# A change to a kernel

A Trainium2 kernel in Tile for eight cores. Each change is traced through the code before it is run; then its result is given, and at the end why.

## The inputs

The reference program's inputs, by name, type and shape, before any split over the cores:

~~~text
x: bfloat16 [64, 256, 128]
adj: bfloat16 [256, 256]
L0_gnn_w3_w: bfloat16 [128, 256]
L0_gnn_w3_b: bfloat16 [128]
L0_gnn_u3_w: bfloat16 [128, 128]
L0_gnn_u3_b: bfloat16 [128]
L0_gnn_w4_w: bfloat16 [128, 256]
L0_gnn_w4_b: bfloat16 [128]
L0_gnn_w5_w: bfloat16 [128, 256]
L0_gnn_w5_b: bfloat16 [128]
L0_gnn_u5_w: bfloat16 [128, 128]
L0_gnn_u5_b: bfloat16 [128]
L1_gnn_Theta1: bfloat16 [640, 128]
L1_gnn_bias: bfloat16 [128]
L2_gnn_weight: bfloat16 [128, 128]
L2_gnn_bias: bfloat16 [128]
L3_gnn_b_lin: bfloat16 [256]
L3_gnn_a: bfloat16 [256]
~~~

## The kernel

This version passes the check below. Parts that the changes do not touch are left out, as marked.

~~~python
import concourse.tile as tile
from concourse import mybir
AL = mybir.AluOpType
AF = mybir.ActivationFunctionType
BF = mybir.dt.bfloat16
F32 = mybir.dt.float32
I32 = mybir.dt.int32
AX = mybir.AxisListType
GROUPS = [[0],[1],[2],[3],[4,5],[6,7]]
class Buf:
    def __init__(self, kind, owner=None):
        self.kind, self.owner = kind, owner
        self.slot = self.t = None
        self.writers, self.readers, self.open = [], [], False
class Op:
    def __init__(self, eng, cost, fn, reads, writes, prio, after=()):
        self.eng, self.cost, self.fn, self.prio, self.mode = eng, cost, fn, prio, "full"
        self.bufs = list(dict.fromkeys(list(reads) + list(writes)))
        deps = list(after)
        for b in reads:
            deps += b.writers
        for b in writes:
            deps += b.writers + b.readers
        for b in reads:
            b.readers.append(self)
        for b in writes:
            b.writers.append(self)
        self.deps = list(dict.fromkeys(d for d in deps if d is not self))
        self.end = None
        self.group = int(prio) - 10 if 10.0 <= prio < 20.0 else None
class Ext:
    eng = "ext"
    def __init__(self, end):
        self.end = end
SLACK = 0.1
LAT = {"ext": 0.0, "PE": 0.2, "ACT": 0.17, "DVE": 0.16, "Pool": 0.17, "DMA": 1.1}
class Sched:
    def __init__(self):
        self.slots, self.free = {}, {}
        self.t = dict.fromkeys(["PE", "ACT", "DVE", "Pool", "DMA"], 0.0)
        self.pending, self.order, self.held = [], [], {}
        self.sources = []
        self.started = False
        self.crit = 10.0
        self.chain_slots, self.chaining = [], False
        self.mode = "full"
    def op(self, eng, cost, fn, reads=(), writes=(), prio=10.0, after=()):
        o = Op(eng, cost, fn, reads, writes, prio, after)
        self.pending.append(o)
        return o
    def can_alloc(self, b):
        n = len(self.free[b.kind])
        if b.kind == "P" and b.owner is not None:
            lead = b.owner == min((o.group for o in self.pending if o.group is not None), default=None)
            return n >= ((1 if lead else 2) if self.held.get(b.owner) else (2 if lead else 4))
        return n >= 1
    def ready(self, o):
        r = 0.0
        for d in o.deps:
            if d.end is None:
                return None
            r = max(r, d.end + (0.0 if d.eng == o.eng != "Pool" else LAT[d.eng] + (SLACK if self.started else 0.0)))
        for b in o.bufs:
            if b.slot is None:
                if not self.can_alloc(b):
                    return None
                r = max(r, min(self.free[b.kind])[0])
        return r
    def place(self, o, eng, start):
        for b in o.bufs:
            if b.slot is None:
                fr = self.free[b.kind]
                pick = min(fr)
# ... lines 74 to 84 left out
        self.t[eng] = o.end
        self.order.append(o)
        if o in self.pending:
            self.pending.remove(o)
        for b in o.bufs:
            self.maybe_release(b)
    def maybe_release(self, b):
        users = b.writers + b.readers
        if b.slot is None or b.open or any(u.end is None for u in users) or getattr(b, "done", False):
            return
        b.done = True
        when = max(u.end + LAT[u.eng] for u in users)
        if self.chaining and b.kind == "P" and b.slot >= 4:
            self.chain_slots.append(when)
        else:
            self.free[b.kind].append((when, b.slot))
        if b.kind == "P":
            self.held[b.owner] -= 1
    def run(self):
        while True:
            best = None
            for o in self.pending:
                r = self.ready(o)
                if r is None:
                    continue
                if isinstance(o.eng, tuple):
                    engs = o.eng[:1] if self.started else o.eng
                else:
                    engs = (o.eng,)
                eng = min(engs, key=lambda e: max(r, self.t[e]) + (o.cost[e] if isinstance(o.cost, dict) else o.cost)
                          + (0.4 if e == "ACT" and o.prio != self.crit and len(engs) > 1 else 0.0))
                s = max(r, self.t[eng])
                pr = o.prio
                if eng == "PE" and o.group is not None and self.started:
                    pr = 3.0 + 0.1 * o.group
                key = (round(s, 3), pr)
                if best is None or key < best[0]:
                    best = (key, o, eng, s)
            for src in self.sources:
                got = src(self)
                if got is not None:
                    s, eng, make = got
                    key = (round(s, 3), 4.0 if eng == "PE" else 1000.0)
                    if best is None or key < best[0]:
                        best = (key, make, eng, s)
            if best is None:
                break
            key, o, eng, s = best
            if not self.started and isinstance(o, Op) and o.prio != self.crit:
                c = o.cost[eng] if isinstance(o.cost, dict) else o.cost
                for q in self.pending:
                    if q.prio == self.crit and (q.eng == eng or (isinstance(q.eng, tuple) and q.eng[0] == eng)):
                        r = self.ready(q)
                        if r is not None and r < s + c - 0.1:
                            o, s = q, max(r, self.t[eng])
                            break
            if not isinstance(o, Op):
                o = o()
            self.place(o, eng, s)
        assert not self.pending, [(o.eng, o.prio) for o in self.pending[:10]]
    def emit(self):
        for o in self.order:
            if o.fn is not None:
                o.fn(o.eng)
def ca(n, ptr=0, src=61):
    return (src + n) / 1200 + 0.093 * ptr
def cd(n):
    return (66 + n) / 960
def cm(n):
    return n / 1950
def input_shard_spec():
    return {"x": (("core_a", "core_b", "hbm"), None, None)}
def kernel(tc, ins, outs):
    nc = tc.nc
    out = outs[0]
    NB = 8
    group_of = {b: (g, i) for g, bs in enumerate(GROUPS) for i, b in enumerate(bs)}
    S = Sched()
    with (
        tc.sbuf_pool(name="const", bufs=1) as cp,
        tc.sbuf_pool(name="state", bufs=1) as sp,
        tc.psum_pool(name="pp", bufs=1) as pp,
    ):
        for kind, n, cols, dt in [("R", 9, 4096, BF), ("A", 5, 2048, BF), ("T", 30, 512, BF), ("D", 2, 1024, BF), ("U", 4, 512, F32), ("C", 16, 8, F32), ("O", 8, 256, BF)]:
            S.slots[kind] = [sp.tile([128, cols], dt, name=f"{kind}{i}") for i in range(n)]
            S.free[kind] = [(0.0, i) for i in range(n)]
        S.slots["P"] = [pp.tile([128, 512], F32, name=f"bank{i}") for i in range(8)]
        chain = S.slots["P"][4:]
        S.free["P"] = [(0.0, i) for i in range(8)]
        every = [sp.tile([128, 8, 2, 128], BF, name=f"every{b}") for b in range(NB)]
        xv = ins["x"][:, :, :].rearrange("b (k p) d -> p b k d", p=128)
        arrive, n_load = {}, 0
        def load(key, dst, src, dur=0.2):
            nonlocal n_load
            nc.sync.dma_start(out=dst, in_=src)
            arrive[key] = Ext(max(2.3, 2.3 + 0.37 * n_load + dur))
            n_load += 1
        xN = [sp.tile([128, len(bs), 2, 128], BF, name=f"xN{g}") for g, bs in enumerate(GROUPS)]
        adjN = cp.tile([128, 2, 256], BF, name="adjN")
        adjE = cp.tile([128, 2, 256], BF, name="adjE")
        wraw = cp.tile([128, 8, 128], BF, name="wraw")
        bias_raw = cp.tile([128, 11], BF, name="bias_raw")
        theta = cp.tile([128, 5, 128], BF, name="theta")
        w2l = cp.tile([128, 128], BF, name="w2l")
        b2row = cp.tile([128, 128], BF, name="b2row")
        blrow = cp.tile([128, 256], BF, name="blrow")
        def load_x(g):
            load(f"x{g}", xN[g][:], xv[:, GROUPS[g][0]:GROUPS[g][-1] + 1])
        def load_w(nm):
            src = ins[f"L0_gnn_{nm}_w"][:, :]
            if nm[0] == "w":
                i = int(nm[1]) - 3
                load(nm, wraw[:, 2 * i:2 * i + 2, :], src.rearrange("o (s d) -> o s d", s=2))
            else:
                load(nm, wraw[:, 6 if nm == "u3" else 7, :], src)
        def load_b(i, nm):
            load(nm, bias_raw[:, i:i + 1], ins[nm][:].rearrange("(p o) -> p o", o=1))
        def row(ap, n):
            return ap.rearrange("(o d) -> o d", o=1).broadcast_to([128, n])
        load_x(0)
        load("adjN", adjN[:], ins["adj"][:, :].rearrange("(t p) w -> p t w", p=128))
        for nm in ["w4", "u3", "w3", "w5", "u5"]:
            load_w(nm)
        for i, nm in enumerate(["L0_gnn_w3_b", "L0_gnn_u3_b", "L0_gnn_w4_b", "L0_gnn_w5_b", "L0_gnn_u5_b"]):
            load_b(i, nm)
        for g in range(1, len(GROUPS)):
            load_x(g)
        load("theta", theta[:], ins["L1_gnn_Theta1"][:, :].rearrange("(s f) o -> f s o", f=128))
        load_b(5, "L1_gnn_bias")
        load_b(6, "L2_gnn_bias")
        load("w2l", w2l[:], ins["L2_gnn_weight"][:, :])
        load("b2row", b2row[:], row(ins["L2_gnn_bias"][:], 128))
        load("bl", bias_raw[:, 7:9], ins["L3_gnn_b_lin"][:].rearrange("(h p) -> p h", p=128))
        load("a", bias_raw[:, 9:11], ins["L3_gnn_a"][:].rearrange("(h p) -> p h", p=128))
        load("adjE", adjE[:], ins["adj"][:, :].rearrange("(p k) w -> p k w", k=2))
        load("blrow", blrow[:], row(ins["L3_gnn_b_lin"][:], 256))
        ident = cp.tile([128, 128], BF, name="ident")
        cent = cp.tile([128, 128], BF, name="cent")
        id125 = cp.tile([128, 128], BF, name="id125")
        idhalf = cp.tile([128, 128], BF, name="idhalf")
        meanm = cp.tile([128, 128], BF, name="meanm")
        onesm = cp.tile([128, 128], BF, name="onesm")
        halfm = cp.tile([128, 128], BF, name="halfm")
        mhalf = cp.tile([128, 4], F32, name="mhalf")
        def diag(t, base, fill):
            nc.gpsimd.memset(t[:], base)
            nc.gpsimd.affine_select(out=t[:], in_=t[:], compare_op=AL.not_equal, fill=fill,
                                    base=0, pattern=[[-1, 128]], channel_multiplier=1)
        diag(ident, 0.0, 1.0)
        diag(cent, -1.0 / 128, 1.0 - 1.0 / 128)
        nc.vector.memset(meanm[:], 1.0 / 128)
        nc.vector.memset(mhalf[:], -0.5)
        diag(idhalf, 0.0, 0.5)
        nidhalf = cp.tile([128, 128], BF, name="nidhalf")
        diag(nidhalf, 0.0, -0.5)
        diag(id125, 0.0, 1.25)
        nc.gpsimd.memset(onesm[:], 1.0)
        nc.gpsimd.memset(halfm[:], 0.5)
        SEL = cp.tile([128, 16, 2], BF, name="SEL")
        DEL = cp.tile([128, 16, 2], BF, name="DEL")
        for r in range(4):
            nc.gpsimd.tensor_copy(SEL[32 * r:32 * r + 32].rearrange("p m k -> p (m k)"), ident[32 * r:32 * r + 32, 32 * r:32 * r + 32])
        nc.gpsimd.tensor_copy(DEL[:, 0:1], SEL[:, 0:1])
        nc.gpsimd.tensor_tensor(DEL[:, 1:16], SEL[:, 1:16], SEL[:, 0:15], AL.subtract)
        bias = cp.tile([128, 11], F32, name="bias")
        bz = cp.tile([128, 3], F32, name="bz")
        nbl = cp.tile([128, 2], F32, name="nbl")
        b1 = bias[:, 5:6]
        b2 = bias[:, 6:7]
        Z = cp.tile([128, 2, 63], BF, name="Z")
        nc.gpsimd.memset(Z[:], 0.0)
        L = cp.tile([128, 2, 128], BF, name="L")
        nc.gpsimd.memset(L[:], 0.25)
        adjT = cp.tile([128, 2, 256], BF, name="adjT")
        wT = cp.tile([128, 5, 128], BF, name="wT")
        th = cp.tile([128, 3, 128], BF, name="th")
        tht = cp.tile([128, 128], F32, name="tht")
        consts = Ext(3.0)
        arr = lambda *k: [consts] + [arrive[x] for x in k]
        ready = {}
        def f_adjT(p):
            for s in range(2):
                for t in range(2):
                    nc.tensor.matmul(p.t[:, t * 256 + s * 128:t * 256 + (s + 1) * 128], adjN[:, s, t * 128:(t + 1) * 128], ident[:], start=True, stop=True, skip_group_check=True)
        def setup_adjT():
            p = Buf("P")
            S.op("PE", cm(512), lambda e: f_adjT(p), [], [p], 9.0, arr("adjN"))
            ready["adjT"] = [S.op("DVE", cd(512), lambda e: nc.vector.tensor_copy(adjT[:].rearrange("p t n -> p (t n)"), p.t[:]), [p], [], 9.0)]
        def setup_w(key, dst, parts):
            p = Buf("P")
            def fn(e):
                for i, (srcs, idm) in enumerate(parts):
                    for j, x in enumerate(srcs):
                        nc.tensor.matmul(p.t[:, i * 128:(i + 1) * 128], wraw[:, x, :], idm[:], start=j == 0, stop=j == len(srcs) - 1, skip_group_check=True)
            n = len(parts) * 128
            S.op("PE", cm(2 * n), fn, [], [p], 10.05, arr(*key))
            o = S.op("DVE", cd(n), lambda e: nc.vector.tensor_copy(dst, p.t[:, 0:n].rearrange("p (a b) -> p a b", b=128)), [p], [], 10.05)
            for k in key:
                ready[k] = [o]
        def f_bias0(e):
            nc.vector.tensor_copy(bias[:, 0:5], bias_raw[:, 0:5])
            nc.vector.tensor_tensor(bz[:, 0:1], bias[:, 0:1], bias[:, 1:2], AL.add)
            nc.vector.tensor_tensor(bz[:, 1:2], bias[:, 2:3], bias[:, 1:2], AL.add)
            nc.vector.tensor_tensor(bz[:, 2:3], bias[:, 3:4], bias[:, 4:5], AL.add)
            nc.vector.tensor_scalar(bz[:, 0:2], bz[:, 0:2], 0.5, None, AL.mult)
        def f_bias1(e):
            nc.vector.tensor_copy(bias[:, 5:11], bias_raw[:, 5:11])
            nc.vector.tensor_scalar(nbl[:], bias[:, 7:9], -1.0, None, AL.mult)
            for h in range(2):
                nc.vector.tensor_copy(Z[:, h, 31:32], bias_raw[:, 9 + h:10 + h])
                nc.vector.tensor_scalar(L[:, h, :], L[:, h, :], bias[:, 9 + h:10 + h], None, AL.mult)
        def f_th(e):
            nc.gpsimd.tensor_tensor(th[:, 1, :], theta[:, 1, :], theta[:, 3, :], AL.add)
            nc.gpsimd.tensor_tensor(tht[:], theta[:, 2, :], theta[:, 4, :], AL.add)
            nc.gpsimd.tensor_tensor(th[:, 0, :], theta[:, 0, :], tht[:], AL.subtract)
            nc.gpsimd.tensor_tensor(th[:, 2, :], tht[:], tht[:], AL.add)
        setup_adjT()
        setup_w(("w4", "u3"), wT[:, 1:4:2, :], [((2, 3), ident), ((6,), ident)])
        setup_w(("w3",), wT[:, 0:1, :], [((0, 1), ident)])
        setup_w(("w5", "u5"), wT[:, 2:5:2, :], [((4, 5), ident), ((7,), idhalf)])
        ready["bz"] = [S.op("DVE", 0.37, f_bias0, [], [], 10.05, arr("L0_gnn_w3_b", "L0_gnn_u3_b", "L0_gnn_w4_b", "L0_gnn_w5_b", "L0_gnn_u5_b"))]
        ready["bias"] = [S.op("DVE", 0.7, f_bias1, [], [], 10.06, arr("L1_gnn_bias", "L2_gnn_bias", "bl", "a"))]
        ready["th"] = [S.op("Pool", 1.55, f_th, [], [], 10.06, arr("theta"))]
        T_ = lambda: Buf("T")
        C_ = lambda: Buf("C")
        xF, h4T, h4N = {}, {}, {}
        def mmseq(ps, terms):
            for i, (lhsT, rhs) in enumerate(terms):
                nc.tensor.matmul(ps, lhsT, rhs, start=i == 0, stop=i == len(terms) - 1, skip_group_check=True)
        def front(g):
            GB = len(GROUPS[g])
            T, Q = GB * 256, GB * 2
            pr = 10.0 + g
            qs = [slice(q * 128, (q + 1) * 128) for q in range(Q)]
            P_ = lambda: Buf("P", owner=g)
            def nb(b, q):
                return b.t[:, q * 128:(q + 1) * 128]
            def pe(cols, fn, reads, dst, needs=()):
                S.op("PE", cm(cols), lambda e: fn(), reads, [dst], pr, [o for k in needs for o in ready.get(k) or [arrive[k]]])
            def gemm(terms, needs=()):
                p = P_()
                if g > 1:
                    pe(T * len(terms), lambda: mmseq(p.t[:, 0:T], [(w, x.t[:, 0:T]) for w, x in terms]), [x for _, x in terms], p, needs)
                    return p
                for i, (w, x) in enumerate(terms):
                    pe(T, lambda i=i, w=w, x=x: nc.tensor.matmul(p.t[:, 0:T], w, x.t[:, 0:T], start=i == 0, stop=i == len(terms) - 1, skip_group_check=True), [x], p, needs)
                return p
            def perq(terms, reads, p=None):
                p = p or P_()
                def fn():
                    for q in range(Q):
                        mmseq(p.t[:, qs[q]], [f(q) for f in terms])
                def one(i, f):
                    for q in range(Q):
                        lhsT, rhs = f(q)
                        nc.tensor.matmul(p.t[:, qs[q]], lhsT, rhs, start=i == 0 and q == 0, stop=i == len(terms) - 1, skip_group_check=True)
                if len(reads) == len(terms) and g <= 1:
                    for i, f in enumerate(terms):
                        pe(T, lambda i=i, f=f: one(i, f), [reads[i]], p)
                else:
                    pe(T * len(terms), fn, reads, p)
                return p
            def evac(p, dst=None, fast=True):
                dst = dst or T_()
                def fn(e):
                    (nc.scalar.copy if e == "ACT" else nc.vector.tensor_copy)(dst.t[:, 0:T], p.t[:, 0:T])
                S.op(("ACT", "DVE"), {"ACT": ca(T), "DVE": cd(T)}, fn, [p], [dst], pr)
                return dst
            def act(p, func, bias=None, scale=1.0, needs=()):
                dst = T_()
                kw = {} if bias is None else {"bias": bias}
                S.op("ACT", ca(T, bias is not None), lambda e: nc.scalar.activation(dst.t[:, 0:T], p.t[:, 0:T], func, scale=scale, **kw), [p], [dst], pr, [o for k in needs for o in ready[k]])
                return dst
            def tt(a, b, op, pool=False):
                dst = T_()
                eng = "Pool" if pool else "DVE"
                S.op(eng, 0.08 + T / 600 if pool else cd(T / 2), lambda e: (nc.gpsimd if pool else nc.vector).tensor_tensor(dst.t[:, 0:T], a.t[:, 0:T], b.t[:, 0:T], op), [a, b], [dst], pr)
                return dst
            def rsqrt(sq, col, fl, op, vp):
                def fn():
                    for q in range(Q):
                        nc.tensor.matmul(vp.t[:, q:q + 1], sq.t[:, qs[q]], col, start=True, stop=True, skip_group_check=True)
                pe(60 * Q, fn, [sq], vp)
                v, rs = C_(), C_()
                S.op("DVE", 0.075, lambda e: nc.vector.tensor_scalar(v.t[:, 0:Q], vp.t[:, 0:Q], fl, None, op), [vp], [v], pr)
                S.op("Pool", 0.32 + 0.165 * Q, lambda e: nc.gpsimd.tensor_tensor(rs.t[:, 0:Q], v.t[:, 0:Q], mhalf[:, 0:Q], AL.pow), [v], [rs], pr)
                return rs
            def q3(ap):
                return ap.rearrange("p (q d) -> p q d", d=128)
            def scaled(x, rs, func):
                dst = T_()
                op0, v = (AL.max, 0.0) if func == AF.Relu else (AL.mult, 1.0)
                def fn(e):
                    if e == "DVE":
                        nc.vector.scalar_tensor_tensor(q3(dst.t[:, 0:T]), q3(x.t[:, 0:T]), v, rs.t[:, 0:Q].unsqueeze(2).broadcast_to([128, Q, 128]), op0, AL.mult)
                        return
                    for q in range(Q):
                        nc.scalar.activation(nb(dst, q), x.t[:, qs[q]], func, scale=rs.t[:, q:q + 1])
                S.op(("ACT", "DVE"), {"ACT": Q * ca(128, 1), "DVE": cd(T)}, fn, [x, rs], [dst], pr)
                return dst
            def layernorm(xs):
                xc = gemm([(cent[:], x) for x in xs])
                sq = act(xc, AF.Square)
                xn = perq([lambda q, x=x: (x.t[:, qs[q]], cent[:]) for x in xs], xs)
                rs = rsqrt(sq, meanm[:, 0:1], 1e-5, AL.add, xc)
                dn = scaled(xn, rs, AF.Relu)
                p = perq([lambda q: (nb(dn, q), ident[:])], [dn])
                return evac(p), dn
            def agg(hN, A):
                p = P_()
                def fn():
                    for b in range(GB):
                        mmseq(p.t[:, b * 256:(b + 1) * 256], [(nb(hN, 2 * b + t), A[:, t, :]) for t in range(2)])
                pe(2 * T, fn, [hN], p, ["adjT"])
                return p
            p = P_()
            def xt():
                for q in range(Q):
                    nc.tensor.matmul(p.t[:, qs[q]], xN[g][:, q // 2, q % 2, :], ident[:], start=True, stop=True, skip_group_check=True)
            pe(T, xt, [], p, [f"x{g}"])
            xT = evac(p)
            hT, hN = layernorm([xT])
            for step in range(5):
                mT = evac(agg(hN, adjT))
                r = act(gemm([(wT[:, 3, :], hT), (wT[:, 1, :], mT)], ["w4"]), AF.Tanh, bz[:, 1:2], 0.5, ["bz"])
                z = act(gemm([(wT[:, 3, :], hT), (wT[:, 0, :], mT)], ["w3"]), AF.Tanh, bz[:, 0:1], 0.5)
                rh = tt(r, hT, AL.mult)
                hv = act(gemm([(wT[:, 2, :], mT), (wT[:, 4, :], hT), (wT[:, 4, :], rh)], ["w5"]), AF.Tanh, bz[:, 2:3])
                if g > 99:
                    parts = [hT, hv, tt(tt(hv, hT, AL.subtract), z, AL.mult)]
                    if step < 4:
                        hT = evac(gemm([(idhalf[:], x) for x in parts]))
                        hN = evac(perq([lambda q, x=hT: (nb(x, q), ident[:])], [hT]))
                    else:
                        xT = evac(gemm([(ident[:], xT)] + [(idhalf[:], x) for x in parts]))
                    continue
                zh = tt(z, hT, AL.mult, pool=g > 0)
                zv = tt(z, hv, AL.mult)
                parts = [(hT, idhalf), (zh, nidhalf), (hv, idhalf), (zv, idhalf)]
                if step < 4:
                    hN = evac(perq([lambda q, x=x, i=i: (x.t[:, qs[q]], i[:]) for x, i in parts], [x for x, _ in parts]))
                    hT = evac(gemm([(i[:], x) for x, i in parts]))
                else:
                    xT = evac(gemm([(ident[:], xT)] + [(i[:], x) for x, i in parts]))
            h, hn = layernorm([xT])
            m = agg(hn, adjN)
            m2 = P_()
            def nat_agg(hn=hn):
                for b in range(GB):
                    for k in range(2):
                        mmseq(m2.t[:, (2 * b + k) * 128:(2 * b + k + 1) * 128],
                              [(adjN[:, t, k * 128:(k + 1) * 128], nb(hn, 2 * b + t)) for t in range(2)])
            pe(2 * T, nat_agg, [hn], m2)
            x1n = evac(m2)
            x1 = evac(m)
            x2 = evac(agg(x1n, adjN))
            o1 = act(gemm([(th[:, 0, :], h), (th[:, 1, :], x1), (th[:, 2, :], x2)], ["th"]), AF.Relu, b1, needs=["bias"])
            h, hn = layernorm([xT, o1])
            y = evac(agg(hn, adjT))
            ps = gemm([(w2l[:], h), (w2l[:], y)], ["w2l", "b2row", "adjE", "blrow"])
            sq = act(ps, AF.Square, b2)
            yn = perq([lambda q: (meanm[:], b2row[:]), lambda q: (nb(h, q), w2l[:]), lambda q: (nb(y, q), w2l[:])], [h, y])
            rs = rsqrt(sq, onesm[:, 0:1], 1e-24, AL.max, ps)
            yb = scaled(yn, rs, AF.Identity)
            px = perq([lambda q, x=xT: (ident[:], nb(x, q)), lambda q: (ident[:], nb(o1, q)), lambda q: (nb(yb, q), ident[:])], [xT, o1, yb])
            xF[g] = evac(px)
            h4T[g], h4N[g] = layernorm([xF[g]])
            for b_ in (xF[g], h4T[g], h4N[g]):
                b_.open = True
        class Batch:
            def __init__(self, b):
                self.b, self.left, self.units, self.prepped, self.closed = b, 64, [], False, False
                self.g, self.bl = group_of[b]
                self.m_of, self.n_red = {}, 0
            def prep(self):
                g, bl = self.g, self.bl
                pr = 1.0 + self.b * 0.1
                ups, sp_ = Buf("P"), Buf("P")
                self.sp = sp_
                hT = h4T[g]
                def lin(dst, t):
                    hb = hT.t[:, bl * 256:(bl + 1) * 256]
                    for h in range(2):
                        nc.tensor.matmul(dst.t[:, h * 256:(h + 1) * 256], adjT[:, t, h * 128:(h + 1) * 128], hb, start=True, stop=True, skip_group_check=True)
                S.op("PE", cm(512), lambda e: lin(ups, 0), [hT], [ups], pr)
                S.op("PE", cm(512), lambda e: lin(sp_, 1), [hT], [sp_], pr)
                self.nu, self.sd, self.uN = Buf("T"), Buf("D"), Buf("T" if self.chain else "U")
                self.keep = (self.nu, self.sd, self.uN) + (() if self.chain else (sp_,))
                def uv(h):
                    return ups.t[:, h * 256:(h + 1) * 256].rearrange("p (g m k) -> p g m k", k=2, g=4)
                def f_nu(h, sign):
                    lo, hi = (0, 2 * self.split[h][0]) if sign > 0 else (2 * self.split[h][0], 32 - self.split[h][2])
                    if hi > lo:
                        nv = self.nuv(h).rearrange("p m g k -> p g m k")
                        nc.scalar.activation(nv[:, :, lo:hi], uv(h)[:, :, lo:hi], AF.Identity,
                                             bias=(bias[:, 7 + h:8 + h] if sign > 0 else nbl[:, h:h + 1]), scale=float(sign))
                def f_uf(h):
                    lo = 32 - self.split[h][2]
                    if lo < 32:
                        nc.scalar.activation(self.ufv(h)[:, :, lo:32], uv(h)[:, :, lo:32], AF.Identity, bias=bias[:, 7 + h:8 + h])
                for h in range(2):
                    S.op("ACT", 0.24, lambda e, h=h: f_nu(h, 1), [ups], [self.nu], pr)
                    S.op("ACT", 0.24, lambda e, h=h: f_nu(h, -1), [ups], [self.nu], pr)
                    S.op("ACT", ca(512), lambda e, h=h: nc.scalar.copy(
                        self.sdv(h), sp_.t[:, h * 256:(h + 1) * 256].unsqueeze(2).broadcast_to([128, 256, 2])), [sp_], [self.sd], pr)
                if self.chain:
                    up = Buf("P")
                    def f_un(e):
                        for t in range(2):
                            nc.tensor.matmul(up.t[:, t * 256:(t + 1) * 256], hT.t[:, bl * 256 + t * 128:bl * 256 + (t + 1) * 128], adjT[:, 0, :], start=True, stop=False, skip_group_check=True)
                            nc.tensor.matmul(up.t[:, t * 256:(t + 1) * 256], meanm[:], blrow[:], start=False, stop=True, skip_group_check=True)
                    S.op("PE", cm(1024), f_un, [hT], [up], pr)
                    S.op("ACT", ca(512), lambda e: nc.scalar.copy(self.uN.t[:], up.t[:]), [up], [self.uN], pr)
                else:
                    for h in range(2):
# ... lines 500 to 504 left out
                def einit():
                    Ef = self.E.t[:]
                    nc.tensor.matmul(Ef, id125[:], adjE[:].rearrange("p k j -> p j k"), start=True, stop=False, skip_group_check=True)
                    for h in range(2):
                        nc.tensor.matmul(Ef, L[:, h, :], self.sd.t[:, h * 512:(h + 1) * 512], start=False, stop=False, skip_group_check=True)
                S.op("PE", cm(1536), lambda e: einit(), [self.sd], [self.E], pr)
                self.prepped = True
            def nuv(self, h):
                return self.nu.t[:, h * 256:(h + 1) * 256].rearrange("p (m g k) -> p m g k", m=32, g=4)
            def ufv(self, h):
                return self.uN.t[:, h * 256:(h + 1) * 256].rearrange("p (g m k) -> p g m k", m=32, g=4)
            def sdv(self, h):
                return self.sd.t[:, h * 512:(h + 1) * 512].rearrange("p (j k) -> p j k", k=2)
            def reduce(self, h, m, R):
                self.n_red += 1
                for gg in range(4):
                    nc.tensor.matmul(self.E.t[32 * gg:32 * gg + 32, :], Z[:, h, 31 - m:63 - m], R[gg],
                                     start=False, stop=self.n_red == 64, skip_group_check=True, tile_position=(0, 32 * gg))
            def take(self, kind, n):
                u = (kind, len([k for k, _ in self.units if k == kind]))
                self.units.append(u)
                self.left -= n
                if self.left == 0:
                    for x in self.keep:
                        x.open = False
                        closing.append(x)
                    self.assign()
                    self.post()
                return u
            def assign(self):
                n = {k: len([1 for q, _ in self.units if q == k]) for k in ("dma", "dve", "act")}
                na = n["act"] // 2
                _, d, a = min((abs(2 * d - n["dma"]) + (8 * (na - a) if self.chain else abs(2 * a - na)), d, a) for d in range(n["dma"] + 1) for a in range(na + 1)
                              if 0 <= 16 - d - a <= n["dve"])
                self.split = [(d, 16 - d - a, 2 * a), (n["dma"] - d, n["dve"] - (16 - d - a), n["act"] - 2 * a)]
                pos = {"dma": [], "dve": [], "act": []}
                for h in range(2):
                    D, V, A = self.split[h]
                    pos["dma"].append([(h, 2 * i) for i in range(D)])
                    pos["dve"].append([(h, 2 * D + 2 * i) for i in range(V)])
                    pos["act"].append([(h, 2 * D + 2 * V + i) for i in range(A)])
                for k, (p0, p1) in pos.items():
                    for i, hm in enumerate(p0 + p1):
                        self.m_of[(k, i)] = hm
            def red2(self, u, R):
                for mm_ in range(2):
                    def fn(e, mm_=mm_):
                        h, m = self.m_of[u]
                        self.reduce(h, m + mm_, [R.t[:, (mm_ * 4 + gg) * 512:(mm_ * 4 + gg + 1) * 512] for gg in range(4)])
                    o = S.op("PE", 0.26, fn, [R], [], 5.0, after=self.E.writers[:1])
                    o.mode = "col"
                    o.bufs.append(self.E)
                    self.E.writers.append(o)
            def dma_unit(self):
                R = Buf("R")
                R.open = True
                u = ("dma", len([k for k, _ in self.units if k == "dma"]))
                def f_copy(e):
                    h, m = self.m_of[u]
                    nc.gpsimd.tensor_copy(R.t[:].bitcast(I32).rearrange("p (a j) -> p a j", a=8),
                                          self.nuv(h)[:, m:m + 2].rearrange("p m g k -> p (m g k)").bitcast(I32).unsqueeze(2).broadcast_to([128, 8, 256]))
                def f_dma(e):
                    h, m = self.m_of[u]
                    nc.gpsimd.dma_start(out=R.t[:].rearrange("p (a x) -> p a x", a=8),
                                        in_=self.sd.t[:, h * 512:(h + 1) * 512].unsqueeze(1).broadcast_to([128, 8, 512]), accum_op=AL.add)
                first = S.op("Pool", 1.83, f_copy, [self.nu], [R], 900.0)
                S.pending.remove(first)
                S.op("Pool", 0.9, f_dma, [], [R], 20.0)
                S.op("DMA", 2.91, None, [self.sd], [R], 20.0)
                rl = S.op("DVE", 1.14, lambda e: nc.vector.tensor_scalar(R.t[:], R.t[:], 0.0, None, AL.max), [], [R], 20.0)
                self.red2(u, R)
                R.open = False
                inflight.append(rl)
                self.take("dma", 2)
                return first
            def dve_unit(self):
                R = Buf("R")
                R.open = True
                u = ("dve", len([k for k, _ in self.units if k == "dve"]))
                def f(e):
                    h, m = self.m_of[u]
                    nc.vector.tensor_tensor(R.t[:].rearrange("p (a j k) -> p a j k", a=8, k=2), self.sdv(h).unsqueeze(1).broadcast_to([128, 8, 256, 2]),
                                            self.nuv(h)[:, m:m + 2].rearrange("p m g k -> p (m g) k").unsqueeze(2).broadcast_to([128, 8, 256, 2]), AL.max)
                first = S.op("DVE", 2.2, f, [self.nu, self.sd], [R], 900.0)
# ... lines 589 to 593 left out
            def ptr_unit(self):
                R = Buf("A")
                R.open = True
                u = ("act", len([k for k, _ in self.units if k == "act"]))
                def f(gg, k):
                    h, m = self.m_of[u]
                    nc.scalar.activation(R.t[:].rearrange("p (g j k) -> p g j k", g=4, k=2)[:, gg, :, k], self.sp.t[:, h * 256:(h + 1) * 256],
                                         AF.Relu, bias=self.ufv(h)[:, gg, m, k:k + 1])
                ops = [S.op("ACT", 0.36, lambda e, gg=gg, k=k: f(gg, k), [self.sp, self.uN], [R], 30.0) for gg in range(4) for k in range(2)]
                def fr(e):
                    h, m = self.m_of[u]
                    self.reduce(h, m, [R.t[:, gg * 512:(gg + 1) * 512] for gg in range(4)])
# ... lines 606 to 614 left out
            def act_unit(self):
                R = Buf("A")
# ... lines 617 to 620 left out
                def f_chain(half):
# ... lines 622 to 629 left out
                    W = SEL if begin else DEL
# ... lines 631 to 636 left out
                for half in range(2):
                    C = chain_buf[half]
# ... lines 639 to 646 left out
                def fr(e):
                    h, m = self.m_of[u]
                    self.reduce(h, m, [R.t[:, gg * 512:(gg + 1) * 512] for gg in range(4)])
# ... lines 650 to 658 left out
            def post(self):
# ... lines 660 to 663 left out
                O = Buf("O")
# ... lines 665 to 668 left out
                def f_send(e):
                    Ov = k2(O.t[:])
                    cc.remote_dma_broadcast_einops(every[b][:], Ov, remote_sem=cc.sems[b], repeat="R p k d -> S p R k d")
                    cc.wait_inc(cc.sems[b], 16, acquire=[every[b][:]])
                    ov = out[:, :, :].rearrange("(r b) (p k) d -> b p r (k d)", b=NB, k=2)
                    nc.sync.dma_start(out=ov[b], in_=every[b][:].rearrange("p r k d -> p r (k d)"))
# ... lines 675 to 677 left out
            def tail_whole(self, E, Ev, O):
                g, bl, pr = self.g, self.bl, 0.0
                mx, nmx, sm, rc = C_(), C_(), C_(), C_()
                S.op("DVE", 0.6, lambda e: nc.vector.tensor_reduce(mx.t[:, 0:2], E.t[:].rearrange("p (j k) -> p k j", k=2), AX.X, AL.max), [E], [mx], pr)
                S.op("DVE", 0.075, lambda e: nc.vector.tensor_scalar(nmx.t[:, 0:2], mx.t[:, 0:2], -0.8, None, AL.mult), [mx], [nmx], pr)
                P = Buf("T")
# ... lines 684 to 689 left out
                def f_pt(e):
                    for jb in range(2):
                        for k in range(2):
                            nc.tensor.matmul(ptp.t[:, (2 * jb + k) * 128:(2 * jb + k + 1) * 128], P.t[:, k * 256 + jb * 128:k * 256 + (jb + 1) * 128], idhalf[:],
                                             start=True, stop=True, skip_group_check=True)
                S.op("PE", cm(512), f_pt, [P], [ptp], pr)
                S.op("ACT", ca(512), lambda e: nc.scalar.copy(PT.t[:], ptp.t[:]), [ptp], [PT], pr)
                def f_o(e):
                    for k in range(2):
                        mmseq(opx.t[:, 256 + k * 128:256 + (k + 1) * 128], [
                            (xF[g].t[:, bl * 256:(bl + 1) * 256].rearrange("p (n k) -> p k n", k=2)[:, k], ident[:]), (meanm[:], halfm[:])])
                        mmseq(opx.t[:, k * 128:(k + 1) * 128], [
                            (PT.t[:, (2 * jb + k) * 128:(2 * jb + k + 1) * 128], h4N[g].t[:, (2 * bl + jb) * 128:(2 * bl + jb + 1) * 128]) for jb in range(2)])
# ... lines 703 to 707 left out
                S.op("DVE", 0.34, lambda e: nc.vector.scalar_tensor_tensor(O.t[:], tn.t[:, 0:256], 0.5, opx.t[:, 256:512], AL.mult, AL.add), [tn, opx], [O], pr)
            def tail_split(self, E, Ev, O):
# ... lines 710 to 712 left out
                def f_res(e, k):
                    mmseq(opx[k].t[:, 128:256], [(xF[g].t[:, bl * 256:(bl + 1) * 256].rearrange("p (n k) -> p k n", k=2)[:, k], ident[:]), (meanm[:], halfm[:])])
                def f_pt(e, k):
                    for jb in range(2):
                        nc.tensor.matmul(ptp[k].t[:, jb * 128:(jb + 1) * 128], P[k].t[:, jb * 128:(jb + 1) * 128], idhalf[:], start=True, stop=True, skip_group_check=True)
                def f_cp(e, k):
                    (nc.scalar.copy if e == "ACT" else nc.vector.tensor_copy)(PT[k].t[:, 0:256], ptp[k].t[:, 0:256])
                def f_o(e, k):
                    mmseq(opx[k].t[:, 0:128], [(PT[k].t[:, jb * 128:(jb + 1) * 128], h4N[g].t[:, (2 * bl + jb) * 128:(2 * bl + jb + 1) * 128]) for jb in range(2)])
                def f_exp(e, k):
                    nc.scalar.activation(P[k].t[:, 0:256], Ev()[:, :, k], AF.Exp, bias=nmx[k].t[:, 0:1], scale=0.8, accum_out=sm[k].t[:, 0:1])
                def f_tanh(e, k):
                    nc.scalar.activation(tn[k].t[:, 0:128], opx[k].t[:, 0:128], AF.Tanh, scale=rc[k].t[:, 0:1])
                def f_out(e, k):
                    nc.vector.scalar_tensor_tensor(O.t[:, k * 128:(k + 1) * 128], tn[k].t[:, 0:128], 0.5, opx[k].t[:, 128:256], AL.mult, AL.add)
                def each(eng, cost, fn, reads, writes):
                    for k in range(2):
                        S.op(eng(k) if callable(eng) else eng, cost, lambda e, k=k: fn(e, k), [x[k] if isinstance(x, list) else x for x in reads], [x[k] if isinstance(x, list) else x for x in writes], pr + 0.01 * k)
                for k in range(2):
                    S.op("DVE", 0.33, lambda e, k=k: nc.vector.tensor_reduce(mx[k].t[:, 0:1], Ev()[:, :, k], AX.X, AL.max), [E], [mx[k]], pr)
                    S.op("DVE", 0.07, lambda e, k=k: nc.vector.tensor_scalar(nmx[k].t[:, 0:1], mx[k].t[:, 0:1], -0.8, None, AL.mult), [mx[k]], [nmx[k]], pr)
# ... lines 734 to 749 left out
        def current(least=0):
            for B in batches:
                if B.left > least:
                    return B
            return None
        def next_prep(S):
            B = next((B for B in batches if not B.prepped), None)
# ... lines 757 to 769 left out
        def unit_source(eng):
            def src(S):
# ... lines 772 to 774 left out
                B = current(14 if eng == "Pool" else 0)
# ... lines 776 to 781 left out
                if eng == "PE":
# ... lines 783 to 788 left out
                    C = chain_buf[0]
# ... lines 790 to 808 left out
        def last_act(B):
            odd = len([1 for k, _ in B.units if k == "act"]) % 2
            return B.left < (1 if odd else 2)
        S.sources = [unit_source(e) for e in ("DVE", "ACT", "PE", "Pool")]
        S.batches = batches
        S.run()
        ET = mybir.EngineType
# ... lines 816 to 819 left out
~~~

## The check

Each version is built for the chip and then run in the instruction-level simulator with its race detector on. The run must end, and the outputs must be finite and agree with the reference within bounds. A version can fail by a data race, a semaphore race, a deadlock, NaN or inf, wrong values, a read of memory that it has not written, or a refusal by the build. The simulator fills memory that was never written with NaN and refuses most reads of bytes that still belong to an earlier tile. Tile gives a tile its slot at its first write; tiles of one tag take their slots in the order in which the code first writes them, while other ready work may be reordered; a deadlock over slots is found when the kernel is built. The race detector takes semaphore waits and drains, with what follows from them, as order. Queue order serves between TensorE's matmuls and transposes, except in the row-tile case below; on another engine it does not order a compute instruction's write after an earlier compute instruction's read, whatever the distance. It also counts as data races, when nothing orders them, two engines on one PSUM bank and 32-partition quadrant, reads included; two matmuls from different row tiles of one tiling mode into one bank and quadrant; and two Pool instructions in which different Q7 cores both read or both write the same 16 partitions, the cores being counted from each operand's start partition. A wait on an engine's compute instruction covers its earlier compute instructions. Most reads of SBUF or PSUM bytes last written under another tensor's name are refused, padding included.

## Change 1, to the kernel above

~~~diff
--- before.py
+++ after.py
@@ -7,6 +7,8 @@
 I32 = mybir.dt.int32
 AX = mybir.AxisListType
 GROUPS = [[0],[1],[2],[3],[4,5],[6,7]]
+FUSED = {0}
+STATS = {0}
 class Buf:
     def __init__(self, kind, owner=None):
         self.kind, self.owner = kind, owner
@@ -135,7 +137,7 @@
                 for q in self.pending:
                     if q.prio == self.crit and (q.eng == eng or (isinstance(q.eng, tuple) and q.eng[0] == eng)):
                         r = self.ready(q)
-                        if r is not None and r < s + c - 0.1:
+                        if r is not None and r < s + c - 0.2:
                             o, s = q, max(r, self.t[eng])
                             break
             if not isinstance(o, Op):
@@ -257,6 +259,7 @@
         nc.gpsimd.memset(L[:], 0.25)
         adjT = cp.tile([128, 2, 256], BF, name="adjT")
         wT = cp.tile([128, 5, 128], BF, name="wT")
+        wH = cp.tile([128, 4, 128], BF, name="wH")
         th = cp.tile([128, 3, 128], BF, name="th")
         tht = cp.tile([128, 128], F32, name="tht")
         consts = Ext(3.0)
@@ -304,6 +307,9 @@
         setup_w(("w5", "u5"), wT[:, 2:5:2, :], [((4, 5), ident), ((7,), idhalf)])
         ready["bz"] = [S.op("DVE", 0.37, f_bias0, [], [], 10.05, arr("L0_gnn_w3_b", "L0_gnn_u3_b", "L0_gnn_w4_b", "L0_gnn_w5_b", "L0_gnn_u5_b"))]
         ready["bias"] = [S.op("DVE", 0.7, f_bias1, [], [], 10.06, arr("L1_gnn_bias", "L2_gnn_bias", "bl", "a"))]
+        for i, k in enumerate(("w3", "w4", "w5", "u3")):
+            S.op("Pool", 0.3, lambda e, i=i: nc.gpsimd.tensor_scalar(wH[:, i, :], wT[:, i, :], 0.5, None, AL.mult), [], [], 10.05, ready[k])
+            ready[k] = [S.pending[-1]] + ready[k]
         ready["th"] = [S.op("Pool", 1.55, f_th, [], [], 10.06, arr("theta"))]
         T_ = lambda: Buf("T")
         C_ = lambda: Buf("C")
@@ -344,11 +350,11 @@
                 else:
                     pe(T * len(terms), fn, reads, p)
                 return p
-            def evac(p, dst=None, fast=True):
+            def evac(p, dst=None, n=T):
                 dst = dst or T_()
                 def fn(e):
-                    (nc.scalar.copy if e == "ACT" else nc.vector.tensor_copy)(dst.t[:, 0:T], p.t[:, 0:T])
-                S.op(("ACT", "DVE"), {"ACT": ca(T), "DVE": cd(T)}, fn, [p], [dst], pr)
+                    (nc.scalar.copy if e == "ACT" else nc.vector.tensor_copy)(dst.t[:, 0:n], p.t[:, 0:n])
+                S.op(("ACT", "DVE"), {"ACT": ca(n), "DVE": cd(n)}, fn, [p], [dst], pr)
                 return dst
             def act(p, func, bias=None, scale=1.0, needs=()):
                 dst = T_()
@@ -382,7 +388,22 @@
                         nc.scalar.activation(nb(dst, q), x.t[:, qs[q]], func, scale=rs.t[:, q:q + 1])
                 S.op(("ACT", "DVE"), {"ACT": Q * ca(128, 1), "DVE": cd(T)}, fn, [x, rs], [dst], pr)
                 return dst
+            def stats(x, scale, fl, op):
+                v, rs = C_(), C_()
+                for q in range(Q):
+                    dump = T_()
+                    S.op("ACT", ca(128) + 0.09, lambda e, q=q, dump=dump: nc.scalar.activation(
+                        dump.t[:, 0:128], x.t[:, qs[q]], AF.Square, scale=scale ** 0.5, accum_out=v.t[:, q:q + 1]), [x], [dump, v], pr)
+                def f_pow(e):
+                    nc.gpsimd.tensor_scalar(v.t[:, 0:Q], v.t[:, 0:Q], fl, None, op)
+                    nc.gpsimd.tensor_tensor(rs.t[:, 0:Q], v.t[:, 0:Q], mhalf[:, 0:Q], AL.pow)
+                S.op("Pool", 0.42 + 0.165 * Q, f_pow, [v], [rs], pr)
+                return rs
             def layernorm(xs):
+                if g in STATS:
+                    xn = perq([lambda q, x=x: (x.t[:, qs[q]], cent[:]) for x in xs], xs)
+                    dn = scaled(xn, stats(xn, 1.0 / 128, 1e-5, AL.add), AF.Relu)
+                    return evac(perq([lambda q: (nb(dn, q), ident[:])], [dn])), dn
                 xc = gemm([(cent[:], x) for x in xs])
                 sq = act(xc, AF.Square)
                 xn = perq([lambda q, x=x: (x.t[:, qs[q]], cent[:]) for x in xs], xs)
@@ -404,7 +425,50 @@
             pe(T, xt, [], p, [f"x{g}"])
             xT = evac(p)
             hT, hN = layernorm([xT])
-            for step in range(5):
+            parts, W, half = [hT], wT, ident
+            for step in range(5 if g in FUSED else 0):
+                pA, pB, pR = P_(), P_(), P_()
+                late = []
+                for i, x in enumerate(parts):
+                    st, sp_ = i == 0, i == len(parts) - 1
+                    def f_a(x=x, st=st, sp_=sp_, W=W):
+                        for q in range(2):
+                            nc.tensor.matmul(pA.t[:, qs[q]], x.t[:, qs[q]], W[:, 1, :], start=st and q == 0, stop=sp_, skip_group_check=True)
+                    def f_b(x=x, st=st, sp_=sp_, W=W):
+                        for q in range(2):
+                            nc.tensor.matmul(pB.t[:, q * 256:(q + 1) * 256].rearrange("p (w d) -> p w d", w=2), x.t[:, qs[q]], W[:, 0:3:2, :], start=st and q == 0, stop=sp_, skip_group_check=True)
+                    pe(T, f_a, [x], pA, ["w4", "w3", "w5"])
+                    pe(T, lambda x=x, st=st, u=W[:, 3, :]: nc.tensor.matmul(pR.t[:, 0:T], u, x.t[:, 0:T], start=st, stop=False, skip_group_check=True), [x], pR)
+                    late.append(lambda x=x, f_b=f_b: pe(2 * T, f_b, [x], pB))
+                hA = evac(pA)
+                if step:
+                    hT = evac(gemm([(half[:], x) for x in parts]))
+                for f in late:
+                    f()
+                hB = evac(pB, n=512)
+                def gate(u, hW, off, step_, extra=(), hT=hT):
+                    p = pR if hW is hA else P_()
+                    if p is not pR:
+                        pe(T, lambda: nc.tensor.matmul(p.t[:, 0:T], wT[:, u, :], hT.t[:, 0:T], start=True, stop=False, skip_group_check=True), [hT], p)
+                    def f_agg():
+                        for t in range(2):
+                            o = t * step_ + off
+                            nc.tensor.matmul(p.t[:, 0:T], hW.t[:, o:o + 128], adjT[:, t, :], start=False, stop=not extra and t == 1, skip_group_check=True)
+                    pe(2 * T, f_agg, [hW], p, ["adjT"])
+                    for x in extra:
+                        pe(T, lambda: nc.tensor.matmul(p.t[:, 0:T], wT[:, u, :], x.t[:, 0:T], start=False, stop=True, skip_group_check=True), [x], p)
+                    return p
+                r = act(gate(3, hA, 0, 128), AF.Tanh, bz[:, 1:2], 0.5, ["bz"])
+                rh = tt(r, hT, AL.mult)
+                z = act(gate(3, hB, 0, 256), AF.Tanh, bz[:, 0:1], 0.5)
+                hv = act(gate(4, hB, 128, 256, [rh]), AF.Tanh, bz[:, 2:3])
+                a = tt(hT, tt(z, hT, AL.mult), AL.subtract)
+                c = T_()
+                S.op("DVE", cd(T), lambda e, c=c, z=z, hv=hv: nc.vector.scalar_tensor_tensor(c.t[:, 0:T], z.t[:, 0:T], 1.0, hv.t[:, 0:T], AL.add, AL.mult), [z, hv], [c], pr)
+                parts, W, half = [a, c], wH, idhalf
+            if g in FUSED:
+                xT = evac(gemm([(ident[:], xT)] + [(idhalf[:], x) for x in parts]))
+            for step in range(0 if g in FUSED else 5):
                 mT = evac(agg(hN, adjT))
                 r = act(gemm([(wT[:, 3, :], hT), (wT[:, 1, :], mT)], ["w4"]), AF.Tanh, bz[:, 1:2], 0.5, ["bz"])
                 z = act(gemm([(wT[:, 3, :], hT), (wT[:, 0, :], mT)], ["w3"]), AF.Tanh, bz[:, 0:1], 0.5)
@@ -422,12 +486,15 @@
                 zv = tt(z, hv, AL.mult)
                 parts = [(hT, idhalf), (zh, nidhalf), (hv, idhalf), (zv, idhalf)]
                 if step < 4:
-                    hN = evac(perq([lambda q, x=x, i=i: (x.t[:, qs[q]], i[:]) for x, i in parts], [x for x, _ in parts]))
-                    hT = evac(gemm([(i[:], x) for x, i in parts]))
+                    if True:
+                        hN = evac(perq([lambda q, x=x, i=i: (x.t[:, qs[q]], i[:]) for x, i in parts], [x for x, _ in parts]))
+                        hT = evac(perq([lambda q, x=hN: (nb(x, q), ident[:])], [hN]))
+                    else:
+                        hT = evac(gemm([(i[:], x) for x, i in parts]))
+                        hN = evac(perq([lambda q, x=hT: (nb(x, q), ident[:])], [hT]))
                 else:
                     xT = evac(gemm([(ident[:], xT)] + [(i[:], x) for x, i in parts]))
             h, hn = layernorm([xT])
-            m = agg(hn, adjN)
             m2 = P_()
             def nat_agg(hn=hn):
                 for b in range(GB):
@@ -436,15 +503,17 @@
                               [(adjN[:, t, k * 128:(k + 1) * 128], nb(hn, 2 * b + t)) for t in range(2)])
             pe(2 * T, nat_agg, [hn], m2)
             x1n = evac(m2)
-            x1 = evac(m)
+            x1 = evac(perq([lambda q, x=x1n: (nb(x, q), ident[:])], [x1n]))
             x2 = evac(agg(x1n, adjN))
             o1 = act(gemm([(th[:, 0, :], h), (th[:, 1, :], x1), (th[:, 2, :], x2)], ["th"]), AF.Relu, b1, needs=["bias"])
             h, hn = layernorm([xT, o1])
             y = evac(agg(hn, adjT))
-            ps = gemm([(w2l[:], h), (w2l[:], y)], ["w2l", "b2row", "adjE", "blrow"])
-            sq = act(ps, AF.Square, b2)
             yn = perq([lambda q: (meanm[:], b2row[:]), lambda q: (nb(h, q), w2l[:]), lambda q: (nb(y, q), w2l[:])], [h, y])
-            rs = rsqrt(sq, onesm[:, 0:1], 1e-24, AL.max, ps)
+            if g in STATS:
+                rs = stats(yn, 1.0, 1e-24, AL.max)
+            else:
+                ps = gemm([(w2l[:], h), (w2l[:], y)])
+                rs = rsqrt(act(ps, AF.Square, b2), onesm[:, 0:1], 1e-24, AL.max, ps)
             yb = scaled(yn, rs, AF.Identity)
             px = perq([lambda q, x=xT: (ident[:], nb(x, q)), lambda q: (ident[:], nb(o1, q)), lambda q: (nb(yb, q), ident[:])], [xT, o1, yb])
             xF[g] = evac(px)
~~~

### Trace

1. Hunks in order.
- `FUSED`/`STATS`: both are `{0}`, so they select front group 0 (one batch, T=256, Q=2).
- Run loop: the slack 0.1 becomes 0.2, which affects scheduling choice only.
- `wH`: a new const tile [128,4,128] bf16, 1 KiB per partition.
- Pool ops: four `tensor_scalar` ops write `wH[:, i, :]` from `wT[:, i, :]`.
- `evac`: gains a width `n`, touching T slots and P banks.
- `stats`: new ACT squares with `accum_out` into a C slot, then two Pool ops.
- `layernorm`: a STATS branch.
- Fused GRU loop: Bufs `pA`, `pB`, `pR` in PSUM, `hA`, `hB` in T slots, and `gate`.
- Old loop: `hT` now comes from a transpose of `hN`.
- `agg(hn, adjN)` for `x1` is replaced by a transpose of `x1n`.
- `yn`/`ps`: reordered, and the `needs` list is dropped.

2. Slack constant. `r < s + c - 0.2` only decides which op is placed. Dependencies still come from `ready`, so the line cannot reorder a reader before its writer.

3. `wH`. Index 0 is w3, 1 is w4, 2 is w5 and 3 is u3, which matches `setup_w`'s destinations (`1:4:2` for w4/u3, `2:5:2` for w5/u5). All operands are SBUF bf16, so Pool may touch them. Can the read of `wH[:, 3, :]` precede its write? The `pR` op has no `needs`, but `wH` is used only from step 1, after `pA` of step 0, which waits on w4, w3 and w5. The u3 op becomes ready together with the w4 op and costs 0.3, so it is placed long before. In step 0 `wT[:, 3, :]` has arrived by 3.61, while `hT` of group 0 is ready only about 6.4. This closes.

4. `stats`. Each q writes `v.t[:, q:q + 1]` by `accum_out`, the same form as `f_exp`. The scale `(1/128) ** 0.5` inside Square gives the mean of squares. Pool touches only C tiles in SBUF, not PSUM. `f_pow` alters `v` in place and then reads it; Tile orders that, and `v` has no other user. For `yn`, the term `meanm` times `b2row` supplies b2 (128 rows of b2/128), so omitting the activation bias is right. Values close.

5. Algebra of the fused step. `pA` is h W4 in node-major form; `f_agg` uses `hW.t[:, o:o + 128]` as lhsT and `adjT[:, t, :]` as rhs, giving W4-aggregated features by node. In `pB` each q block of 256 holds W0 then W2, so offsets 0 and 128 with stride 256 fit `z` and `hv`. `a = h - z*h` and `c = (z+1)*hv`, halved, equal the four old parts. The intended mathematics is right.

6. PSUM flags as intended. `start=st and q == 0` clears the bank's bits once. q=1 then overwrites where bits are clear, and the second part accumulates. The Trainium skill says on its PSUM page that a first_mm matmul clears the whole bank's bits in the quadrants it writes; the sequence fits that rule if every matmul of a group reaches one bank.

7. Does every matmul of a group reach its own bank? The bodies are closures that run later: `S.op(..., lambda e: fn(), ...)` stores them, and `emit` calls `o.fn(o.eng)` over `self.order` after placement. `front` runs its five-trip loop to the end before its ops can be emitted. In the loop:
`pA, pB, pR = P_(), P_(), P_()`
`def f_a(x=x, st=st, sp_=sp_, W=W):` with `nc.tensor.matmul(pA.t[:, qs[q]], ...`
The defaults bind `x`, `st`, `sp_` and `W`, but not `pA`. `pA` is a local of `front`, rebound on each trip. The same holds for `pB.t` in `f_b` and for `pR.t` in the lambda `x=x, st=st, u=W[:, 3, :]`.

8. By hand. Trip 0 makes Buf pA0; `pe(T, f_a, [x], pA, ...)` records pA0 in the scheduler, so a bank is given to pA0. `hA = evac(pA)` passes pA0 as a parameter, so the copy reads pA0's bank. Trips 1 to 3 do likewise. Trip 4 makes pA4, and the name stays there. At emission the trip-0 `f_a` looks up `pA` and gets pA4: the matmuls write pA4's bank, while the copy reads pA0's. The middle trip 2 behaves the same way; only trip 4 is consistent. Could `gate` rescue this? Its `p = pR if hW is hA else P_()` is evaluated on the call, so its aggregate goes to the right pR0, and the trip-0 seed matmul with `start=True` goes to pR4. The two halves of r's sum land in different banks unless the slots coincide.

9. Which bank is pA0's, and who wrote it? `S.free["P"]` starts as eight `(0.0, i)`, and the printed part of `place` uses `pick = min(fr)`, so never-used banks go first. Arrival times are 2.3 + 0.37·n + 0.2: x0 2.5, adjN 2.87, w4 3.24, u3 3.61, w3 3.98, w5 4.35, u5 4.72. x1 is load 12, at about 6.9. Allocations before the fused loop are adjT, w4/u3, w3, w5/u5, group 0's transpose, `xn` and the transpose of `dn`. That is seven, taking banks 0 to 6.

10. Group 0's `hT` is ready near 6.4: transpose to 2.63, copy to 3.09, `xn` to 3.39, two squares to 4.09, pow to 5.0, scaled to 5.5, transpose and copy to 6.3. So the eighth allocation is plausibly made by the fused step, and with ties going to the earlier pending op it is pA0, on bank 7. The rest of `place` is left out, so the number is an estimate. On it, `hA = evac(pA0)` reads columns 0:256 of a bank no instruction has written, unless one of pA4, pR4 and pB4 also receives bank 7.

11. Does `pB` add to this? `evac(pB, n=512)` reads a whole bank. pB0's recycled bank may have had only 128 or 256 columns written by its setup or group-0 user, so further unwritten columns can be read. Where banks were already fully written, the copies give stale finite values instead.

12. Ordering consequences. Tile follows actual accesses to the fixed `bank` tiles, so misdirected writes are still synchronised. No race or slot deadlock follows.

13. Remaining hunks. `hT` from `hN` by identity is a plain transpose. `x1` as the transpose of `x1n` equals the removed aggregate, since both use adjN. The dropped `needs` on `ps` gave only scheduler timing; those loads are emitted at trace time before any compute, and Tile orders them. These close.

14. Weighing. The unbound `pA`, `pB`, `pR` are certain on every schedule to send the first four steps' products to the last step's banks, barring coincident slots. The first consumer is the copy of pA0, whose bank is on the estimate still unwritten, so the forecast is a read of never-written PSUM. If that bank had been filled, the same fault would show as wrong values.

Verdict before the run: it reads memory that it has not written, or goes out of bounds (chance of passing: 4 in 100).

### Result

The version read memory that it had not written, or went out of bounds.

~~~text
concourse.bass_interp.WorkerFailure: Worker process crashed during simulation: 1 (exit code 1), 2 (exit code 1), 3 (exit code 1), 4 (exit code 1), 5 (exit code 1), 6 (exit code 1), 7 (exit code 1), 8 (exit code 1)
Worker 1 raised RuntimeError: Attempt to read data for psum tensor bank0_177 (id: 1) accessed memory that's partially uninitialized
(The other workers' errors are in this exception's `raised`, and on stderr.)
~~~

## Trying a fix

Steps 7 to 9 found this. Worker 1's `bank0_177` is a PSUM bank; its "partially uninitialized" read likely is step 9's `evac(pB, n=512)` on a recycled bank, since group 0's 256-column transpose probably took slot 0. Binding `pA`, `pB` and `pR` per trip supplies the lost writes.

~~~diff
--- before.py
+++ after.py
@@ -432,12 +432,12 @@
                 for i, x in enumerate(parts):
                     st, sp_ = i == 0, i == len(parts) - 1
-                    def f_a(x=x, st=st, sp_=sp_, W=W):
+                    def f_a(x=x, st=st, sp_=sp_, W=W, pA=pA):
                         for q in range(2):
                             nc.tensor.matmul(pA.t[:, qs[q]], x.t[:, qs[q]], W[:, 1, :], start=st and q == 0, stop=sp_, skip_group_check=True)
-                    def f_b(x=x, st=st, sp_=sp_, W=W):
+                    def f_b(x=x, st=st, sp_=sp_, W=W, pB=pB):
                         for q in range(2):
                             nc.tensor.matmul(pB.t[:, q * 256:(q + 1) * 256].rearrange("p (w d) -> p w d", w=2), x.t[:, qs[q]], W[:, 0:3:2, :], start=st and q == 0, stop=sp_, skip_group_check=True)
                     pe(T, f_a, [x], pA, ["w4", "w3", "w5"])
-                    pe(T, lambda x=x, st=st, u=W[:, 3, :]: nc.tensor.matmul(pR.t[:, 0:T], u, x.t[:, 0:T], start=st, stop=False, skip_group_check=True), [x], pR)
+                    pe(T, lambda x=x, st=st, u=W[:, 3, :], pR=pR: nc.tensor.matmul(pR.t[:, 0:T], u, x.t[:, 0:T], start=st, stop=False, skip_group_check=True), [x], pR)
                     late.append(lambda x=x, f_b=f_b: pe(2 * T, f_b, [x], pB))
                 hA = evac(pA)
~~~

Each trip's matmuls now write the Bufs that the scheduler recorded: `pA` and `pR` get 256 columns, `pB` all 512, which are exactly the columns read. The defaults change neither the planned order nor any space total. `gate` is called within its own trip, so its names hold. The main remaining risk is a second fault in the new `stats` path or in left-out lines, which this stop could have hidden. Chance of passing: 88 in 100.

The patched version passed the check.

The pass confirms that binding the three names removes the failure; it does not show which copy read the bank. The patched version was not run on a chip. The patch cures the fault and gives up nothing: no order or space is added. "step 9's `evac(pB, n=512)`" is false: step 11 names that copy. Slot 0 for the transpose rests in part on left-out lines of `place`. No other printed closure needs mending.

## Why change 1 failed

A Python closure reads an enclosing name when it is called; a default keeps the value of its own trip. Before the change, `gemm` and `perq` made a fresh `p` on each call, so the trips shared none. `late` runs within its trip and needs no binding. A chip (not run) would be harmed: the Trainium skill's PSUM page says data persists from earlier kernels, so the copies take leftovers.

The trace in hindsight. The forecast before the first run was right. Steps 7 and 8 decided it, and step 11 gives the likely failing read.

Step 3, "`wT[:, 3, :]` has arrived by 3.61", is false: 3.61 is raw `u3`. A 0.26 matmul, 0.2 latency and 0.335 copy put `wT` near 4.41, still before 6.4. Step 4, "Pool touches only C tiles in SBUF", leaves out the constant tile `mhalf`, which `f_pow` reads; it is in SBUF too, so the conclusion stands.

Step 14, "the first consumer is the copy of pA0, whose bank is on the estimate still unwritten", does not fit as the reported fault: the bank named was partly written, and step 9's count makes it a used one. Step 10's bank 7 for pA0 was a guess: part of `place` is left out, and the tie it assumes ignores that only the `pA` operation waits for `w4`, `w3` and `w5`, while those of `pR` and `pB` have no `needs`. The first result settles stale finite values against an unwritten read, in favour of the latter.

To carry over. When a change builds deferred closures in a loop that rebinds buffers on each trip, check that every buffer used in the body is bound to its own trip, and compare it with the buffer passed to the scheduler and to the later copy.
